# A change to a kernel

A Trainium2 kernel in raw Bass for eight cores. Each change is traced through the code before it is run; then its result is given, and at the end why.

## The inputs

From the reference program:

~~~python
kernel_name = 'mk_conv_preact_d2_conv_nhwc256_b5a441'
_drawn_inputs = setup_inputs
def setup_inputs(seed: int = 0):
    np.random.seed(seed)
    _w = jnp.asarray
    def _rec_inputs():
        import jax
        import jax.numpy as jnp
        _gk = jax.random.key(seed)
        x = -8.268e-05 + 0.9999 * jax.random.normal(jax.random.fold_in(_gk, 1), (16, 112, 112, 256), jnp.float32)
        return x
    x = _rec_inputs()
    def _L0_conv_setup():
        import jax, jax.numpy as jnp
        import numpy as np
        @jax.custom_vjp
        def ste_sign(x):
            return jnp.where(x >= 0, jnp.ones((), x.dtype), -jnp.ones((), x.dtype))
        def _ste_fwd(x):
            return (ste_sign(x), x)
        def _ste_bwd(x, g):
            return (g * (jnp.abs(x) <= 1).astype(g.dtype),)
        ste_sign.defvjp(_ste_fwd, _ste_bwd)
        key = jax.random.key(seed)
        k1, k2 = jax.random.split(key)
        x = jax.random.normal(k1, (16, 112, 112, 256), dtype=jnp.float32)
        kernel = jax.random.normal(k2, (3, 3, 256, 1), dtype=jnp.float32) * 0.1
        return {'x': x, 'kernel': kernel}
    _L0_conv_all = _L0_conv_setup()
    _L0_conv_in = {k: v for k, v in _L0_conv_all.items() if k in ('kernel', )}
    del _L0_conv_all
    def _L1_conv_setup():
        import jax, jax.numpy as jnp
        import numpy as np
        @jax.custom_vjp
        def ste_sign(x):
            return jnp.where(x >= 0, jnp.ones((), x.dtype), -jnp.ones((), x.dtype))
        def _ste_fwd(x):
            return (ste_sign(x), x)
        def _ste_bwd(x, g):
            return (g * (jnp.abs(x) <= 1).astype(g.dtype),)
        ste_sign.defvjp(_ste_fwd, _ste_bwd)
        key = jax.random.key(seed)
        k1, k2 = jax.random.split(key)
        x = jax.random.normal(k1, (16, 112, 112, 256), dtype=jnp.float32)
        kernel = jax.random.normal(k2, (3, 3, 256, 1), dtype=jnp.float32) * 0.1
        return {'x': x, 'kernel': kernel}
    _L1_conv_all = _L1_conv_setup()
    _L1_conv_in = {k: v for k, v in _L1_conv_all.items() if k in ('kernel', )}
    del _L1_conv_all
    return {
        "x": x,
        "L0_conv_kernel": _L0_conv_in["kernel"],
        "L1_conv_kernel": _L1_conv_in["kernel"],
    }
def setup_inputs(seed=0):
    import zlib
    import numpy as np
    out = dict(_drawn_inputs(seed))
    spreads = {}
    factors = {}
    for name, (base, spread) in spreads.items():
        noise = np.random.default_rng([zlib.crc32(name.encode()), seed]).standard_normal(out[name].shape)
        drawn = base * np.exp(spread * noise) if base else spread * noise
        out[name] = jnp.asarray(drawn.astype(out[name].dtype))
    for name, factor in factors.items():
        out[name] = (out[name] * factor).astype(out[name].dtype)
    return out
~~~

## The kernel

This version passes the check below.

~~~python
from contextlib import ExitStack
import numpy as np
import concourse.bass as bass
from concourse import mybir
from concourse.bass_utils import run_bass_kernel_spmd
ALU = mybir.AluOpType
ACT = mybir.ActivationFunctionType
F32 = mybir.dt.float32
BF16 = mybir.dt.bfloat16
FP8 = mybir.dt.float8e4
U32 = mybir.dt.uint32
NCORES = 8
N, H, W, C = 16, 112, 112, 256
GROUP = 8
CC = C // NCORES
GROUPS = CC // GROUP
ITEMS = GROUPS * N
BLOCK = 4
BLOCKS = ITEMS // BLOCK
LAYERS = 2
TAPS = 3
M = 128
PITCH = H + 1
GROUP_BANDS = GROUP * TAPS * PITCH
FIRST_BANDS = GROUP_BANDS + M - PITCH
BANDS = GROUPS * GROUP_BANDS
BAND_W = BANDS + M - PITCH
ROW_W = M + BANDS + M
BAND_ROW = TAPS * PITCH
COPIES = 28
BUFFERS = 7
SLOTS = 4
SLOT_PITCH = 128
MEAN1_AT = W
MEANS0_AT = W + 1
PAIR = 2
AHEAD = 3
HALF = GROUP // 2
SINGLE_BLOCKS = 3
SINGLE = SINGLE_BLOCKS * BLOCK
BETWEEN = 6
EARLY_BLOCKS = 4
LEAD = 6
GAIN_FROM = 3
BY_SCALAR = (1, 3)
COMPARE_LEAD = 3
WARM_UP = (45, 12, 22)
RING = 2
SUMS = 16
PAIRS = SUMS // PAIR
STORE_ITEMS = 2
HALVED = 2
CONSTANTS = 2 + 2 * LAYERS
DMA = 16
def sign_conv_kernel(nc, x, k, out):
    band_rows = nc.dram_tensor("band_rows", [LAYERS * COPIES, ROW_W], FP8, kind="Internal").ap()
    with ExitStack() as ctx:
        def sb(name, shape, dt):
            return ctx.enter_context(nc.sbuf_tensor(name, shape, dt))
        def sem(name):
            return ctx.enter_context(nc.semaphore(name))
        blocks = sb("blocks", [H, BUFFERS, BLOCK, GROUP, W], F32)
        bands = [sb(f"bands{layer}", [H + layer, BAND_W], FP8) for layer in range(LAYERS)]
        signs = [sb(f"signs{layer}", [H + layer, RING, GROUP, W + 2], BF16) for layer in range(LAYERS)]
        unread = [sb(f"unread{layer}", [H, RING, GROUP, W], BF16) for layer in range(LAYERS)]
        pair_sums = sb("pair_sums", [H, PAIRS, 1 + PAIR], F32)
        other_totals = sb("other_totals", [H, SUMS], F32)
        means0 = sb("means0", [H, 2, PAIR], F32)
        conv_sums = sb("conv_sums", [H, SUMS], F32)
        compared = sb("compared", [H, GROUP, W], BF16)
        averager = sb("averager", [H, H], F32)
        idle = sb("idle", [H, M], BF16)
        taps = sb("taps", [CC, LAYERS, TAPS, TAPS], F32)
        tap_rows = sb("tap_rows", [CC, LAYERS * BAND_ROW + 2], FP8)
        zeros = sb("zeros", [LAYERS * COPIES, M], FP8)
        tap_sums = sb("tap_sums", [CC, 3, TAPS], F32)
        sum_rows = sb("sum_rows", [CC, TAPS, PITCH], FP8)
        slots = ctx.enter_context(nc.psum_tensor("slots", [M, SLOTS, GROUP, SLOT_PITCH], F32))
        taps_loaded = sem("taps_loaded")
        idle_set = sem("idle_set")
        zeros_set = sem("zeros_set")
        taps_signed = sem("taps_signed")
        taps_placed = sem("taps_placed")
        tap_sums_ready = sem("tap_sums_ready")
        sum_rows_ready = sem("sum_rows_ready")
        first_rows_stored = [sem(f"first_rows_stored{layer}") for layer in range(LAYERS)]
        other_rows_stored = [sem(f"other_rows_stored{layer}") for layer in range(LAYERS)]
        first_bands = [sem(f"first_bands{layer}") for layer in range(LAYERS)]
        other_bands = [sem(f"other_bands{layer}") for layer in range(LAYERS)]
        constants_set = sem("constants_set")
        first_loaded = [sem(f"first_loaded{i}") for i in range(SINGLE)]
        loaded = [sem(f"loaded{b}") for b in range(BUFFERS)]
        stored = [sem(f"stored{b}") for b in range(BUFFERS)]
        image_sum_ready = sem("image_sum_ready")
        conv_sum_ready = sem("conv_sum_ready")
        own_mean0_ready = sem("own_mean0_ready")
        means_ready = sem("means_ready")
        means0_taken = sem("means0_taken")
        sign_ready = [sem("sign0_ready"), sem("sign1_ready")]
        conv_ready = [sem("conv0_ready"), sem("conv1_ready")]
        added = sem("added")
        totals_ready = sem("totals_ready")
        compared_ready = sem("compared_ready")
        def item(i):
            b, j = divmod(i, BLOCK)
            return blocks[:, b % BUFFERS, j, :, :]
        def slot(i):
            return slots[0:H, i % SLOTS, :, 0:W]
        def carried(i):
            return (i + AHEAD) // PAIR if (i + AHEAD) % PAIR == 0 and i + AHEAD < ITEMS else None
        def taken(i):
            return i // PAIR - SLOTS // PAIR + 1
        def mean1_of(i):
            return slots[0:H, i % SLOTS, 0, MEAN1_AT:MEAN1_AT + 1]
        def carried_means0(i):
            return slots[0:H, i % SLOTS, 0, MEANS0_AT:MEANS0_AT + PAIR]
        def mean1_and_carried(i):
            return slots[0:H, i % SLOTS, 0, MEAN1_AT:MEANS0_AT + PAIR]
        def own_mean0(i):
            return slots[0:H, i % SLOTS, 0, MEANS0_AT:MEANS0_AT + 1]
        def mean0_of(i):
            return means0[:, i // PAIR % 2, i % PAIR:i % PAIR + 1]
        def by_scalar(i):
            return SINGLE <= i < ITEMS and i % BLOCK in BY_SCALAR
        def image_sum(i):
            return pair_sums[:, i // PAIR % PAIRS, 1 + i % PAIR:2 + i % PAIR]
        def conv_sum(i):
            return conv_sums[:, i % SUMS:i % SUMS + 1]
        def total_of(i):
            if carried(i) is not None:
                return pair_sums[:, carried(i) % PAIRS, 0:1]
            return other_totals[:, i % SUMS:i % SUMS + 1]
        def total_and_carried(i):
            return pair_sums[:, carried(i) % PAIRS, :]
        def sign_of(layer, i):
            return signs[layer][0:H, i % RING, :, 1:W + 1]
        def valid(i):
            return 0 <= i < ITEMS
        def store_items(b):
            return STORE_ITEMS if b + 1 < BLOCKS else 1
        def parts(i):
            return [slice(0, GROUP)] if i < ITEMS - HALVED else [slice(0, HALF), slice(HALF, GROUP)]
        def parts_before(i):
            return i + max(0, i - (ITEMS - HALVED))
        block = ctx.enter_context(nc.Block())
        @block.sync
        def _(sp):
            def load(b):
                if b >= BUFFERS:
                    sp.wait_ge(stored[b % BUFFERS], b // BUFFERS * (BLOCK // STORE_ITEMS) * DMA)
                sp.dma_start(blocks[:, b % BUFFERS, :, :, :], x[b]).then_inc(loaded[b % BUFFERS], DMA)
            def load_first(i):
                sp.dma_start(item(i), x[i // BLOCK, :, i % BLOCK, :, :]).then_inc(first_loaded[i], DMA)
            def store(i, items, channels):
                b, j = divmod(i, BLOCK)
                sp.dma_start(out[b, :, j:j + items, channels, :], blocks[:, b % BUFFERS, j:j + items, channels, :]
                             ).then_inc(stored[b % BUFFERS], DMA)
            def store_rows(layer, c0, c1, signal):
                sp.dma_start(
                    band_rows[layer * COPIES:(layer + 1) * COPIES, M + c0 * BAND_ROW:M + c1 * BAND_ROW].rearrange(
                        "r (c t) -> c r t", c=c1 - c0),
                    tap_rows[c0:c1, layer * BAND_ROW:(layer + 1) * BAND_ROW].unsqueeze(1).broadcast_to(
                        [c1 - c0, COPIES, BAND_ROW])).then_inc(signal, DMA)
            def load_bands(layer, first, end, signal):
                for h in range(0, H, COPIES):
                    start = layer * COPIES * ROW_W + M + 1 - h + first
                    src = bass.AP(band_rows.tensor, start, [[ROW_W - 1, COPIES], [1, end - first]])
                    sp.dma_start(bands[layer][h:h + COPIES, first:end], src).then_inc(signal, DMA)
            sp.dma_start(taps[:, :, :, :], k).then_inc(taps_loaded, DMA)
            load_first(0)
            load_first(1)
            sp.wait_ge(zeros_set, 2)
            for end in (0, ROW_W - M):
                sp.dma_start(band_rows[:, end:end + M], zeros[:, :]).then_inc(first_rows_stored[0], DMA)
            for layer in range(LAYERS):
                sp.wait_ge(taps_placed, (layer + 1) * TAPS)
                store_rows(layer, 0, GROUP + 1, first_rows_stored[layer])
            load_first(2)
            load_first(3)
            sp.wait_ge(first_rows_stored[0], 3 * DMA)
            load_bands(0, 0, FIRST_BANDS, first_bands[0])
            for i in range(SLOTS, BETWEEN):
                load_first(i)
            sp.wait_ge(first_rows_stored[1], DMA)
            load_bands(1, 0, FIRST_BANDS, first_bands[1])
            sp.wait_ge(sum_rows_ready, 3)
            sp.dma_start(bands[1][H:H + 1, 0:BANDS].rearrange("p (c t) -> p c t", c=CC),
                         sum_rows[:, :, :].rearrange("c d t -> c (d t)")).then_inc(first_bands[1], DMA)
            for i in range(BETWEEN, SINGLE):
                load_first(i)
            for b in range(SINGLE_BLOCKS, EARLY_BLOCKS):
                load(b)
            sp.dma_start(bands[1][H:H + 1, BANDS:], zeros[0:1, 0:BAND_W - BANDS]).then_inc(other_bands[1], DMA)
            for layer in range(LAYERS):
                store_rows(layer, GROUP + 1, CC, other_rows_stored[layer])
            load(EARLY_BLOCKS)
            for layer in range(LAYERS):
                sp.wait_ge(other_rows_stored[layer], DMA)
                load_bands(layer, FIRST_BANDS, BAND_W, other_bands[layer])
            for b in range(EARLY_BLOCKS + 1, BUFFERS):
                load(b)
            for b in range(BLOCKS):
                count = store_items(b)
                for i in range(b * BLOCK, (b + 1) * BLOCK, count):
                    for part, channels in enumerate(parts(i)):
                        sp.wait_ge(added, parts_before(i) + count + part)
                        store(i, count, channels)
                if b >= 1 and b - 1 + BUFFERS < BLOCKS:
                    load(b - 1 + BUFFERS)
            for b in range(BUFFERS):
                sp.wait_ge(stored[b], sum(len(parts(i)) for c in range(b, BLOCKS, BUFFERS)
                                          for i in range(c * BLOCK, (c + 1) * BLOCK, store_items(c))) * DMA)
        @block.gpsimd
        def _(pool):
            nc.gpsimd.memset(signs[1][96:H + 1, :, :, :], 1.0).then_inc(constants_set, 1)
            fills = [(signs[layer][0:H, :, :, edge:edge + 1], beside)
                     for layer, beside in enumerate((0.0, 0.5)) for edge in (0, W + 1)]
            fills += [(averager[:, :], 1.0 / (H * W * GROUP))]
            for count, (where, value) in enumerate(fills):
                pool.wait_ge(constants_set, count + 1)
                nc.gpsimd.memset(where, value).then_inc(constants_set, 1)
            for i in range(ITEMS):
                pool.wait_ge(conv_sum_ready, i + 1)
                if i >= SUMS:
                    pool.wait_ge(means_ready, i - SUMS + 1)
                nc.gpsimd.tensor_tensor(total_of(i), image_sum(i), conv_sum(i), ALU.subtract).then_inc(totals_ready, 1)
        @block.scalar
        def _(act):
            def sum_image(i):
                b, j = divmod(i, BLOCK)
                if i < SINGLE:
                    act.wait_ge(first_loaded[i], DMA)
                elif j == 0:
                    whole = sum(c % BUFFERS == b % BUFFERS for c in range(SINGLE_BLOCKS, b + 1))
                    act.wait_ge(loaded[b % BUFFERS], whole * DMA)
                if i >= SUMS:
                    act.wait_ge(means_ready, i - SUMS + 1)
                if i >= RING:
                    act.wait_ge(image_sum_ready, i - RING + 1)
                nc.scalar.activation(unread[0][:, i % RING, :, :], item(i), ACT.Copy,
                                     accum_out=image_sum(i)).then_inc(image_sum_ready, 1)
            def sum_conv(i):
                act.wait_ge(conv_ready[0], i + 1)
                if i >= SUMS:
                    act.wait_ge(means_ready, i - SUMS + 1)
                if i >= RING:
                    act.wait_ge(conv_sum_ready, i - RING + 1)
                nc.scalar.activation(unread[1][:, i % RING, :, :], slot(i), ACT.Copy,
                                     accum_out=conv_sum(i)).then_inc(conv_sum_ready, 1)
            def take_means(i):
                act.wait_ge(means_ready, i + 1)
                nc.scalar.copy(means0[:, carried(i) % 2, :], carried_means0(i)).then_inc(means0_taken, 1)
            def compare(i):
                act.wait_ge(means0_taken, taken(i))
                if any(map(by_scalar, range(i))):
                    act.wait_ge(sign_ready[0], max(filter(by_scalar, range(i))) + 1)
                nc.scalar.activation(compared[:, :, :], item(i), ACT.Sign, bias=mean0_of(i), scale=-1.0
                                     ).then_inc(compared_ready, 1)
            summed = SLOTS
            for i in range(summed):
                sum_image(i)
            for i in range(ITEMS):
                if i >= 1 and carried(i - 1) is not None:
                    take_means(i - 1)
                sum_conv(i)
                end = min(summed + (1 if i < GAIN_FROM else 2), i + 1 + LEAD, ITEMS)
                for j in range(summed, end):
                    sum_image(j)
                summed = end
                if by_scalar(i + COMPARE_LEAD):
                    compare(i + COMPARE_LEAD)
        @block.vector
        def _(dve):
            nc.vector.memset(idle[:, :].bitcast(U32), 0).then_inc(idle_set, 1)
            nc.vector.memset(tap_rows[:, :].bitcast(U32), 0).then_inc(zeros_set, 1)
            nc.vector.memset(zeros[:, :].bitcast(U32), 0).then_inc(zeros_set, 1)
            dve.wait_ge(taps_loaded, DMA)
            nc.vector.tensor_scalar(taps[:, :, :, :], taps[:, :, :, :], 0.0, 0.5,
                                    ALU.is_ge, ALU.subtract).then_inc(taps_signed, 1)
            dve.wait_ge(taps_signed, 1)
            dve.wait_ge(zeros_set, 2)
            for layer in range(LAYERS):
                row = tap_rows[:, layer * BAND_ROW:(layer + 1) * BAND_ROW].rearrange("c (d t) -> c d t", d=TAPS)
                for dy in range(TAPS):
                    nc.vector.tensor_scalar(row[:, :, TAPS - 1 - dy], taps[:, layer, dy, :],
                                            -4.0, None, ALU.mult, saturate=False).then_inc(taps_placed, 1)
            upper, lower, whole = (tap_sums[:, s, :] for s in range(3))
            nc.vector.tensor_tensor(upper, taps[:, 1, 0, :], taps[:, 1, 1, :], ALU.add).then_inc(tap_sums_ready, 1)
            nc.vector.tensor_tensor(lower, taps[:, 1, 1, :], taps[:, 1, 2, :], ALU.add).then_inc(tap_sums_ready, 1)
            dve.wait_ge(tap_sums_ready, 2)
            nc.vector.tensor_tensor(whole, upper, taps[:, 1, 2, :], ALU.add).then_inc(tap_sums_ready, 1)
            dve.wait_ge(tap_sums_ready, 3)
            nc.vector.tensor_scalar(sum_rows[:, :, :], whole.unsqueeze(2).broadcast_to([CC, TAPS, PITCH]),
                                    2.0, None, ALU.mult, saturate=False).then_inc(sum_rows_ready, 1)
            dve.wait_ge(sum_rows_ready, 1)
            nc.vector.tensor_scalar(sum_rows[:, :, 0], lower, 2.0, None, ALU.mult,
                                    saturate=False).then_inc(sum_rows_ready, 1)
            nc.vector.tensor_scalar(sum_rows[:, :, H - 1], upper, 2.0, None, ALU.mult,
                                    saturate=False).then_inc(sum_rows_ready, 1)
            dve.wait_ge(constants_set, CONSTANTS)
            def sign0(i):
                if i < SLOTS:
                    dve.wait_ge(own_mean0_ready, i + 1)
                else:
                    dve.wait_ge(means0_taken, taken(i))
                if i >= RING:
                    dve.wait_ge(conv_ready[0], i - RING + 1)
                if by_scalar(i):
                    dve.wait_ge(compared_ready, sum(map(by_scalar, range(i + 1))))
                    nc.vector.tensor_scalar(sign_of(0, i), compared[:, :, :], 0.0, 0.5,
                                            ALU.is_le, ALU.subtract).then_inc(sign_ready[0], 1)
                else:
                    mean = own_mean0(i) if i < SLOTS else mean0_of(i)
                    nc.vector.tensor_scalar(sign_of(0, i), item(i), mean, 0.5,
                                            ALU.is_ge, ALU.subtract).then_inc(sign_ready[0], 1)
            def bit1(i):
                dve.wait_ge(means_ready, i + 1)
                if i >= RING:
                    dve.wait_ge(conv_ready[1], i - RING + 1)
                nc.vector.scalar_tensor_tensor(sign_of(1, i), slot(i), mean1_of(i), item(i),
                                               ALU.add, ALU.is_le).then_inc(sign_ready[1], 1)
            def add(i):
                for part, channels in enumerate(parts(i)):
                    dve.wait_ge(conv_ready[1], parts_before(i) + 1 + part)
                    nc.vector.tensor_tensor(item(i)[:, channels, :], item(i)[:, channels, :], slot(i)[:, channels, :],
                                            ALU.subtract).then_inc(added, 1)
            for t in range(-1, ITEMS + 3):
                if valid(t + 1):
                    sign0(t + 1)
                if valid(t - 2):
                    bit1(t - 2)
                if valid(t - 3):
                    add(t - 3)
        @block.tensor
        def _(pe):
            def warm_up(count):
                for _ in range(count):
                    nc.tensor.matmul(slots[:, SLOTS - 1, 0, :], idle[:, :], idle[:, :], start=True, stop=True,
                                     skip_group_check=True)
            def bring_own_mean0(i):
                pe.wait_ge(image_sum_ready, i + 1)
                nc.tensor.matmul(own_mean0(i), averager[:, :], image_sum(i),
                                 start=True, stop=True, skip_group_check=True).then_inc(own_mean0_ready, 1)
            def means(i):
                pe.wait_ge(totals_ready, i + 1)
                if carried(i) is None:
                    where, what = mean1_of(i), total_of(i)
                else:
                    pe.wait_ge(image_sum_ready, (carried(i) + 1) * PAIR)
                    where, what = mean1_and_carried(i), total_and_carried(i)
                nc.tensor.matmul(where, averager[:, :], what,
                                 start=False, stop=True, skip_group_check=True).then_inc(means_ready, 1)
            def take_slot(i):
                if i >= SLOTS:
                    pe.wait_ge(added, i - SLOTS + 1)
            def conv(layer, i):
                g = i // N
                if i == 0:
                    pe.wait_ge(first_bands[layer], (H // COPIES + layer) * DMA)
                elif i == N:
                    pe.wait_ge(other_bands[layer], (H // COPIES + layer) * DMA)
                pe.wait_ge(sign_ready[layer], i + 1)
                for c in range(GROUP):
                    for dx in range(TAPS):
                        at = ((g * GROUP + c) * TAPS + dx) * PITCH
                        last = nc.tensor.matmul(
                            slots[:, i % SLOTS, c, 0:W], bands[layer][:, at:at + M],
                            signs[layer][:, i % RING, c, dx:dx + W],
                            start=(layer == 0 and c % HALF == 0 and dx == 0), stop=(layer == 1 and dx == TAPS - 1),
                            skip_group_check=True)
                    if layer == 1 and any(c + 1 == channels.stop for channels in parts(i)):
                        last.then_inc(conv_ready[1], 1)
                if layer == 0:
                    last.then_inc(conv_ready[0], 1)
            pe.wait_ge(idle_set, 1)
            warm_up(WARM_UP[0])
            pe.wait_ge(constants_set, CONSTANTS)
            for i in range(len(WARM_UP) - 1):
                bring_own_mean0(i)
                warm_up(WARM_UP[i + 1])
            bring_own_mean0(SLOTS - 2)
            for t in range(ITEMS + 3):
                if valid(t - 3):
                    conv(1, t - 3)
                if valid(t):
                    take_slot(t)
                    conv(0, t)
                if t == 0:
                    bring_own_mean0(SLOTS - 1)
                if valid(t - 1):
                    means(t - 1)
def build_program():
    nc = bass.Bass("TRN2", target_bir_lowering=False)
    x = nc.dram_tensor("x", [BLOCKS, H, BLOCK, GROUP, W], F32, kind="ExternalInput").ap()
    k = nc.dram_tensor("k", [CC, LAYERS, TAPS, TAPS], F32, kind="ExternalInput").ap()
    out = nc.dram_tensor("out", [BLOCKS, H, BLOCK, GROUP, W], F32, kind="ExternalOutput").ap()
    sign_conv_kernel(nc, x, k, out)
    return nc
def kernel(x, L0_conv_kernel, L1_conv_kernel):
    x = np.asarray(x).reshape(N // BLOCK, BLOCK, H, W, NCORES, GROUPS, GROUP).transpose(4, 5, 0, 2, 1, 6, 3)
    x = np.ascontiguousarray(x).reshape(NCORES, BLOCKS, H, BLOCK, GROUP, W)
    k = np.stack([np.asarray(a).reshape(TAPS, TAPS, C).transpose(2, 0, 1)
                  for a in (L0_conv_kernel, L1_conv_kernel)], axis=1)
    in_maps = [{"x": x[c], "k": np.ascontiguousarray(k[c * CC:(c + 1) * CC])} for c in range(NCORES)]
    res = run_bass_kernel_spmd(build_program(), in_maps, core_ids=list(range(NCORES)))
    out = np.stack([res.results[c]["out"] for c in range(NCORES)])
    out = out.reshape(NCORES, GROUPS, N // BLOCK, H, BLOCK, GROUP, W).transpose(2, 4, 3, 6, 0, 1, 5)
    return np.ascontiguousarray(out).reshape(N, H, W, C)
~~~

## The check

Each version is built for the chip and then run in the instruction-level simulator with its race detector on. The run must end, and the outputs must be finite and agree with the reference within bounds. A version can fail by a data race, a semaphore race, a deadlock, NaN or inf, wrong values, a read of memory that it has not written, or a refusal by the build. The simulator fills memory that was never written with NaN and refuses most reads of bytes that still belong to an earlier tile.

## Change 1, to the kernel above

~~~diff
--- before.py
+++ after.py
@@ -21,12 +21,13 @@
 TAPS = 3
 M = 128
 PITCH = H + 1
-GROUP_BANDS = GROUP * TAPS * PITCH
-FIRST_BANDS = GROUP_BANDS + M - PITCH
-BANDS = GROUPS * GROUP_BANDS
+BAND_ROW = TAPS * PITCH
+CHANNEL_BANDS = LAYERS * BAND_ROW
+FIRST_BANDS = GROUP * CHANNEL_BANDS + M - PITCH
+BANDS = CC * CHANNEL_BANDS
 BAND_W = BANDS + M - PITCH
 ROW_W = M + BANDS + M
-BAND_ROW = TAPS * PITCH
+HALF_CC = CC // 2
 COPIES = 28
 BUFFERS = 7
 SLOTS = 4
@@ -38,8 +39,6 @@
 HALF = GROUP // 2
 SINGLE_BLOCKS = 3
 SINGLE = SINGLE_BLOCKS * BLOCK
-BETWEEN = 6
-EARLY_BLOCKS = 4
 LEAD = 6
 GAIN_FROM = 3
 BY_SCALAR = (1, 3)
@@ -53,14 +52,14 @@
 CONSTANTS = 2 + 2 * LAYERS
 DMA = 16
 def sign_conv_kernel(nc, x, k, out):
-    band_rows = nc.dram_tensor("band_rows", [LAYERS * COPIES, ROW_W], FP8, kind="Internal").ap()
+    band_rows = nc.dram_tensor("band_rows", [COPIES, ROW_W], FP8, kind="Internal").ap()
     with ExitStack() as ctx:
         def sb(name, shape, dt):
             return ctx.enter_context(nc.sbuf_tensor(name, shape, dt))
         def sem(name):
             return ctx.enter_context(nc.semaphore(name))
         blocks = sb("blocks", [H, BUFFERS, BLOCK, GROUP, W], F32)
-        bands = [sb(f"bands{layer}", [H + layer, BAND_W], FP8) for layer in range(LAYERS)]
+        bands = sb("bands", [H + 1, BAND_W], FP8)
         signs = [sb(f"signs{layer}", [H + layer, RING, GROUP, W + 2], BF16) for layer in range(LAYERS)]
         unread = [sb(f"unread{layer}", [H, RING, GROUP, W], BF16) for layer in range(LAYERS)]
         pair_sums = sb("pair_sums", [H, PAIRS, 1 + PAIR], F32)
@@ -71,8 +70,8 @@
         averager = sb("averager", [H, H], F32)
         idle = sb("idle", [H, M], BF16)
         taps = sb("taps", [CC, LAYERS, TAPS, TAPS], F32)
-        tap_rows = sb("tap_rows", [CC, LAYERS * BAND_ROW + 2], FP8)
-        zeros = sb("zeros", [LAYERS * COPIES, M], FP8)
+        tap_rows = sb("tap_rows", [CC, CHANNEL_BANDS + 2], FP8)
+        zeros = sb("zeros", [COPIES, M], FP8)
         tap_sums = sb("tap_sums", [CC, 3, TAPS], F32)
         sum_rows = sb("sum_rows", [CC, TAPS, PITCH], FP8)
         slots = ctx.enter_context(nc.psum_tensor("slots", [M, SLOTS, GROUP, SLOT_PITCH], F32))
@@ -83,10 +82,11 @@
         taps_placed = sem("taps_placed")
         tap_sums_ready = sem("tap_sums_ready")
         sum_rows_ready = sem("sum_rows_ready")
-        first_rows_stored = [sem(f"first_rows_stored{layer}") for layer in range(LAYERS)]
-        other_rows_stored = [sem(f"other_rows_stored{layer}") for layer in range(LAYERS)]
-        first_bands = [sem(f"first_bands{layer}") for layer in range(LAYERS)]
-        other_bands = [sem(f"other_bands{layer}") for layer in range(LAYERS)]
+        first_rows_stored = sem("first_rows_stored")
+        other_rows_stored = sem("other_rows_stored")
+        first_bands = sem("first_bands")
+        other_bands = sem("other_bands")
+        sums_row = sem("sums_row")
         constants_set = sem("constants_set")
         first_loaded = [sem(f"first_loaded{i}") for i in range(SINGLE)]
         loaded = [sem(f"loaded{b}") for b in range(BUFFERS)]
@@ -155,49 +155,9 @@
                 b, j = divmod(i, BLOCK)
                 sp.dma_start(out[b, :, j:j + items, channels, :], blocks[:, b % BUFFERS, j:j + items, channels, :]
                              ).then_inc(stored[b % BUFFERS], DMA)
-            def store_rows(layer, c0, c1, signal):
-                sp.dma_start(
-                    band_rows[layer * COPIES:(layer + 1) * COPIES, M + c0 * BAND_ROW:M + c1 * BAND_ROW].rearrange(
-                        "r (c t) -> c r t", c=c1 - c0),
-                    tap_rows[c0:c1, layer * BAND_ROW:(layer + 1) * BAND_ROW].unsqueeze(1).broadcast_to(
-                        [c1 - c0, COPIES, BAND_ROW])).then_inc(signal, DMA)
-            def load_bands(layer, first, end, signal):
-                for h in range(0, H, COPIES):
-                    start = layer * COPIES * ROW_W + M + 1 - h + first
-                    src = bass.AP(band_rows.tensor, start, [[ROW_W - 1, COPIES], [1, end - first]])
-                    sp.dma_start(bands[layer][h:h + COPIES, first:end], src).then_inc(signal, DMA)
-            sp.dma_start(taps[:, :, :, :], k).then_inc(taps_loaded, DMA)
-            load_first(0)
-            load_first(1)
-            sp.wait_ge(zeros_set, 2)
-            for end in (0, ROW_W - M):
-                sp.dma_start(band_rows[:, end:end + M], zeros[:, :]).then_inc(first_rows_stored[0], DMA)
-            for layer in range(LAYERS):
-                sp.wait_ge(taps_placed, (layer + 1) * TAPS)
-                store_rows(layer, 0, GROUP + 1, first_rows_stored[layer])
-            load_first(2)
-            load_first(3)
-            sp.wait_ge(first_rows_stored[0], 3 * DMA)
-            load_bands(0, 0, FIRST_BANDS, first_bands[0])
-            for i in range(SLOTS, BETWEEN):
+            for i in range(SINGLE):
                 load_first(i)
-            sp.wait_ge(first_rows_stored[1], DMA)
-            load_bands(1, 0, FIRST_BANDS, first_bands[1])
-            sp.wait_ge(sum_rows_ready, 3)
-            sp.dma_start(bands[1][H:H + 1, 0:BANDS].rearrange("p (c t) -> p c t", c=CC),
-                         sum_rows[:, :, :].rearrange("c d t -> c (d t)")).then_inc(first_bands[1], DMA)
-            for i in range(BETWEEN, SINGLE):
-                load_first(i)
-            for b in range(SINGLE_BLOCKS, EARLY_BLOCKS):
-                load(b)
-            sp.dma_start(bands[1][H:H + 1, BANDS:], zeros[0:1, 0:BAND_W - BANDS]).then_inc(other_bands[1], DMA)
-            for layer in range(LAYERS):
-                store_rows(layer, GROUP + 1, CC, other_rows_stored[layer])
-            load(EARLY_BLOCKS)
-            for layer in range(LAYERS):
-                sp.wait_ge(other_rows_stored[layer], DMA)
-                load_bands(layer, FIRST_BANDS, BAND_W, other_bands[layer])
-            for b in range(EARLY_BLOCKS + 1, BUFFERS):
+            for b in range(SINGLE_BLOCKS, BUFFERS):
                 load(b)
             for b in range(BLOCKS):
                 count = store_items(b)
@@ -256,6 +216,30 @@
                     act.wait_ge(sign_ready[0], max(filter(by_scalar, range(i))) + 1)
                 nc.scalar.activation(compared[:, :, :], item(i), ACT.Sign, bias=mean0_of(i), scale=-1.0
                                      ).then_inc(compared_ready, 1)
+            def store_rows(c0, c1, signal):
+                act.dma_start(
+                    band_rows[:, M + c0 * CHANNEL_BANDS:M + c1 * CHANNEL_BANDS].rearrange("r (c t) -> c r t", c=c1 - c0),
+                    tap_rows[c0:c1, 0:CHANNEL_BANDS].unsqueeze(1).broadcast_to([c1 - c0, COPIES, CHANNEL_BANDS])
+                ).then_inc(signal, DMA)
+            def load_bands(first, end, signal):
+                for h in range(0, H, COPIES):
+                    src = bass.AP(band_rows.tensor, M + 1 - h + first, [[ROW_W - 1, COPIES], [1, end - first]])
+                    act.dma_start(bands[h:h + COPIES, first:end], src).then_inc(signal, DMA)
+            act.dma_start(taps[:, :, :, :], k).then_inc(taps_loaded, DMA)
+            act.wait_ge(zeros_set, 2)
+            for end in (0, ROW_W - M):
+                act.dma_start(band_rows[:, end:end + M], zeros[:, :]).then_inc(first_rows_stored, DMA)
+            act.wait_ge(taps_placed, LAYERS * TAPS)
+            store_rows(0, HALF_CC, first_rows_stored)
+            store_rows(HALF_CC, CC, other_rows_stored)
+            act.wait_ge(first_rows_stored, 3 * DMA)
+            load_bands(0, FIRST_BANDS, first_bands)
+            act.wait_ge(sum_rows_ready, 3)
+            act.dma_start(bands[H:H + 1, 0:BANDS].rearrange("p (c t) -> p c t", c=CC)[:, :, BAND_ROW:],
+                          sum_rows[:, :, :].rearrange("c d t -> c (d t)")).then_inc(sums_row, DMA)
+            act.dma_start(bands[H:H + 1, BANDS:], zeros[0:1, 0:BAND_W - BANDS]).then_inc(sums_row, DMA)
+            act.wait_ge(other_rows_stored, DMA)
+            load_bands(FIRST_BANDS, BAND_W, other_bands)
             summed = SLOTS
             for i in range(summed):
                 sum_image(i)
@@ -356,15 +340,17 @@
             def conv(layer, i):
                 g = i // N
                 if i == 0:
-                    pe.wait_ge(first_bands[layer], (H // COPIES + layer) * DMA)
+                    pe.wait_ge(first_bands, H // COPIES * DMA)
+                    if layer == 1:
+                        pe.wait_ge(sums_row, 2 * DMA)
                 elif i == N:
-                    pe.wait_ge(other_bands[layer], (H // COPIES + layer) * DMA)
+                    pe.wait_ge(other_bands, H // COPIES * DMA)
                 pe.wait_ge(sign_ready[layer], i + 1)
                 for c in range(GROUP):
                     for dx in range(TAPS):
-                        at = ((g * GROUP + c) * TAPS + dx) * PITCH
+                        at = (((g * GROUP + c) * LAYERS + layer) * TAPS + dx) * PITCH
                         last = nc.tensor.matmul(
-                            slots[:, i % SLOTS, c, 0:W], bands[layer][:, at:at + M],
+                            slots[:, i % SLOTS, c, 0:W], bands[0:H + layer, at:at + M],
                             signs[layer][:, i % RING, c, dx:dx + W],
                             start=(layer == 0 and c % HALF == 0 and dx == 0), stop=(layer == 1 and dx == TAPS - 1),
                             skip_group_check=True)
~~~

### Trace

1. The diff, hunk by hunk.
 - Constants: `CHANNEL_BANDS` = 2·339 = 678, `FIRST_BANDS` = 8·678 + 15 = 5439, `BANDS` = 32·678 = 21696, `BAND_W` = 21711, `ROW_W` = 21952, `HALF_CC` = 16. `BETWEEN` and `EARLY_BLOCKS` go.
 - `band_rows` becomes [28, 21952]. `bands0` and `bands1` become one `bands` [113, 21711] FP8.
 - `tap_rows` is [32, 680] as before; `zeros` is [28, 128].
 - Semaphores: `first_rows_stored`, `other_rows_stored`, `first_bands` and `other_bands` become single; `sums_row` is new.
 - sync: all band DMAs leave; it loads items 0..11, then blocks 3..6.
 - scalar: it takes over the taps load, zero stores, row stores, band loads, sums row and tail zeros.
 - tensor: new waits, a new `at`, and the operand `bands[0:H + layer, at:at + M]`.

2. Space. The old bands took 2·(4·8·339 + 15) = 21726 bytes per partition, and the new one takes 21711. SBUF does not grow.

3. Row stores. `store_rows(0, HALF_CC, ...)` writes columns 128..10975 of every copy, and the second call writes 10976..21823. The zeros go to 0..127 and 21824..21951. These ranges are disjoint and cover the row. The source `tap_rows[c0:c1, 0:CHANNEL_BANDS]` has layer 0 at 0..338 and layer 1 at 339..677, all zeroed by the memset and then filled by six writes. `act.wait_ge(taps_placed, LAYERS * TAPS)` waits for all six, and `zeros_set` is waited to 2 first. The source is complete.

4. Band loads. Row h of `bands` at column j takes `band_rows` row h % 28, column 129 − h + j. For the first load h runs 0..111 and j 0..5438, so the columns are 18..5567. The zero margin and first row store cover them, and `act.wait_ge(first_rows_stored, 3 * DMA)` requires 48, the total of its three DMAs. Is a partial count possible? No: 48 is reached only when all three have landed in full. The second load touches 5457..21839; the right zeros begin at 21824, and `act.wait_ge(other_rows_stored, DMA)` covers the rest. The Trainium skill's DMA page makes a completion semaphore the ordering for a DMA that reads earlier written bytes, and these waits supply it.

5. Does the new index match the layout? `at` = c·678 + layer·339 + dx·113, with c counted over all 32 channels. A row holds c, layer, dx in the same order. Group 0's largest is 7·678 + 339 + 226 = 5311; 5311 + 128 = 5439 = `FIRST_BANDS`. The last is 31·678 + 565 = 21583; + 128 = 21711 = `BAND_W`. For output rows m = 0..111 on partitions h = 0..111, m + 1 − h lies in −110..112. Negative values fall at indexes 3..112 of the segment before, which are zero; only 0..2 hold taps. A neighbour of the other layer therefore contributes nothing, and the values match.

6. Semaphores at the PE. `first_bands` gets 4·16 = 64 and `pe.wait_ge(first_bands, H // COPIES * DMA)` wants 64. `sums_row` gets 32 and layer 1 wants 32. `other_bands` gets 64 and i = 16 wants 64. During group 0, the PE reads columns below 5439 while the second load writes from 5439 up, so these do not overlap. Counts and order hold.

7. Could the scalar queue stall? It waits on `zeros_set`, `taps_placed` and `sum_rows_ready` before `sum_image(0)`. The vector engine produces these after `taps_loaded`, which scalar has already issued, and before its first wait on a mean. Sync's loads need nothing from scalar. No cycle appears. The DMAs are plain ones, legal from the scalar queue. `load(b)` for b = 3..6 still matches the `whole` counts.

8. The sums row, partition 112. It is written by `bands[H:H + 1, 0:BANDS].rearrange(...)[:, :, BAND_ROW:]`, a [1, 32, 339] destination with step 678 from a [32, 339] source. Both sides hold 10848 elements, and later dims stay within one partition's row. Written columns on partition 112 are c·678 + 339 .. c·678 + 677, plus 21696..21710 by the zeros DMA. `load_bands` covers h = 0..111 only. The halves c·678 .. c·678 + 338 of partition 112 therefore have no writer.

9. Who reads that half? Layer 0 takes `bands[0:H, ...]`, partitions 0..111, and never touches it. Layer 1 takes `bands[0:H + 1, at:at + M]`, 128 columns against a pitch of 113:
 - conv(1, 0), c = 0, dx = 0: columns 339..466, all written.
 - dx = 1: 452..579, written.
 - dx = 2: at = 565, columns 565..692. On partition 112, 565..677 are written, but 678..692 are the start of channel 1's layer 0 half and are unwritten.
 - A middle trip, c = 7: at = 5311, columns 5424..5438 on partition 112 are unwritten.
 - The last channel, c = 31: 21583..21710; its final 15 are the zeros DMA, hence written.
 Each layer 1 dx = 2 matmul, except those for channel 31, reads 15 unwritten bytes.

10. Did the old layout have this gap? There `bands1` row 112 was filled over 0..`BANDS` and zeroed beyond, so the same overrun found the next channel's sums. The interleaving creates the hole, and only the last overrun is still zeroed.

11. Do those columns reach a used result? Stationary columns 113..127 of dx = 2 drive PSUM partitions 113..127, while `slot(i)` reads 0..111. Final outputs would be numerically intact. The operand is still read in full, though, and never-written bytes are NaN in the simulator, so the matmul reads NaN and carries it to partitions 113..127. No wait can help, because no instruction writes those bytes.

12. Weighing. Row stores, band loads, indices, counts and queue order all hold. The one fault is certain on every schedule: the first layer 1 convolution, at c = 0 and dx = 2, reads `bands` partition 112, columns 678..692, which nothing writes. The forecast is a refusal for reading unwritten memory, with NaN on the way as the other name for the same event. A small chance of passing remains because the affected PSUM rows are never consumed.

Verdict before the run: it reads memory that it has not written, or goes out of bounds (chance of passing: 9 in 100).

### Result

The version read memory that it had not written, or went out of bounds.

~~~text
RuntimeError: Attempt to read data for sbuf tensor bands (id: 7) accessed memory that's partially uninitialized
~~~

## Trying a fix

Steps 8 to 11 found this fault: the message's `sbuf tensor bands` is the merged tensor, whose partition 112 lacks columns 678..692 when layer 1 reads 565..692. A repair has to write zeros into every such overrun before the PE's `sums_row` wait ends.

~~~diff
--- before.py
+++ after.py
@@ -72,5 +72,5 @@
         taps = sb("taps", [CC, LAYERS, TAPS, TAPS], F32)
         tap_rows = sb("tap_rows", [CC, CHANNEL_BANDS + 2], FP8)
-        zeros = sb("zeros", [COPIES, M], FP8)
+        zeros = sb("zeros", [CC, M], FP8)
         tap_sums = sb("tap_sums", [CC, 3, TAPS], F32)
         sum_rows = sb("sum_rows", [CC, TAPS, PITCH], FP8)
@@ -229,5 +229,5 @@
             act.wait_ge(zeros_set, 2)
             for end in (0, ROW_W - M):
-                act.dma_start(band_rows[:, end:end + M], zeros[:, :]).then_inc(first_rows_stored, DMA)
+                act.dma_start(band_rows[:, end:end + M], zeros[0:COPIES, :]).then_inc(first_rows_stored, DMA)
             act.wait_ge(taps_placed, LAYERS * TAPS)
             store_rows(0, HALF_CC, first_rows_stored)
@@ -238,4 +238,6 @@
             act.dma_start(bands[H:H + 1, 0:BANDS].rearrange("p (c t) -> p c t", c=CC)[:, :, BAND_ROW:],
                           sum_rows[:, :, :].rearrange("c d t -> c (d t)")).then_inc(sums_row, DMA)
+            act.dma_start(bands[H:H + 1, 0:BANDS].rearrange("p (c t) -> p c t", c=CC)[:, :, 0:M],
+                          zeros[:, :]).then_inc(sums_row, DMA)
             act.dma_start(bands[H:H + 1, BANDS:], zeros[0:1, 0:BAND_W - BANDS]).then_inc(sums_row, DMA)
             act.wait_ge(other_rows_stored, DMA)
@@ -343,5 +345,5 @@
                     pe.wait_ge(first_bands, H // COPIES * DMA)
                     if layer == 1:
-                        pe.wait_ge(sums_row, 2 * DMA)
+                        pe.wait_ge(sums_row, 3 * DMA)
                 elif i == N:
                     pe.wait_ge(other_bands, H // COPIES * DMA)
~~~

Each channel's first 128 columns on partition 112 now hold zeros, which covers the 15 that a `dx` = 2 slice overruns. They end before column 339 of the channel, so no sum is overwritten. `sums_row` reaches 48 and the PE waits for 48. `zeros` grows by four partitions, not in bytes per partition, and `zeros_set` still guards it. Layer 0 reads of partitions 0..111 and writes to partition 112 share no bytes. Chance of passing: 90 in 100.

The patched version passed the check.

The run confirms that the added zeros DMA and the `sums_row` count of 48 pass together; the patched version was not run on a chip. The patch cures the fault and keeps the whole change, at the cost of one more DMA before layer 1. "A repair has to write zeros" is too strong: the bytes need some writer, and the original kernel had sums there, or the read must stop short of them.

## Why change 1 failed

The rule is the check's: a read such as this matmul's may not touch bytes that nothing wrote. It holds for the whole operand, also for stationary columns whose products nobody uses.

In the original kernel the row 112 write of `bands1` covered `0:BANDS` without gaps, so the same overrun met the next channel's sums, and only the last one needed the tail zeros.

By the code only the checker objects: those stationary columns feed PSUM partitions 113..127, and every reader takes `slots[0:H, ...]`. The added zeros therefore change no value that is read later; they only give the bytes a writer. A chip was not run.

The trace in hindsight. Steps 8 and 9 decided it. The result settles the doubt in step 12: unused output partitions do not excuse the read. Step 11 is right that the bytes have no writer, but not that the matmul carries NaN to partitions 113..127: the run stopped at the read.

Step 7 is false twice. "The vector engine produces these after `taps_loaded`" fails for `zeros_set`, whose two memsets precede `dve.wait_ge(taps_loaded, DMA)`. "Sync's loads need nothing from scalar" holds for items 0..11 and blocks 3..6; the reloads of blocks 7..15 wait on `stored`, which follows `added` and so scalar's sums. Neither creates a cycle.

The patched version passed, so the check found no second fault behind the first. It still leaves the rest of each layer 0 half of partition 112, from the channel's column 128 to 338, without a writer. No matmul reads there: layer 0 stops at partition 111, and a layer 1 overrun takes 15 columns.

To carry over. When an operand table is laid out anew, for instance with two layers interleaved in one buffer, check for every partition that the columns a fixed 128-wide read takes past its 113-column pitch have a writer, above all on a row filled by its own strided DMA.
